# A change to a kernel

A Trainium2 kernel in raw Bass. Each change is traced through the code before it is run; then its result is given, and at the end why.

## The inputs

From the reference program:

~~~python
kernel_name = 'mk_vit_tower_cls_d2_tok_img1024_r4_7c70e9'
~~~

The reference program's inputs, by name, type and shape:

~~~text
x: float32 [32, 3, 96, 96]
cls_tok: float32 [1, 1, 256]
L0_tok_W: float32 [256, 768]
L0_tok_b: float32 [256]
L0_tok_cls_token: float32 [1, 1, 256]
L0_tok_pos_embed: float32 [1, 37, 256]
L0_attn_Wq: float32 [256, 256]
L0_attn_Wk: float32 [256, 256]
L0_attn_Wv: float32 [256, 256]
L0_attn_Wo: float32 [256, 256]
L0_ffn_w_gate: float32 [8, 256]
L0_ffn_w_in: float32 [8, 1024, 256]
L0_ffn_w_out: float32 [8, 256, 1024]
L1_attn_Wq: float32 [256, 256]
L1_attn_bq: float32 [256]
L1_attn_Wk: float32 [256, 256]
L1_attn_bk: float32 [256]
L1_attn_Wv: float32 [128, 256]
L1_attn_bv: float32 [128]
L1_attn_Wqv: float32 [512, 256]
L1_attn_bqv: float32 [512]
L1_attn_Ws: float32 [1, 48]
L1_attn_bs: float32 [1]
L1_attn_Wf: float32 [256, 256]
L1_attn_bf: float32 [256]
L1_attn_Wr1: float32 [512, 256]
L1_attn_br1: float32 [512]
L1_attn_Wr2: float32 [256, 512]
L1_attn_br2: float32 [256]
L1_attn_g1: float32 [256]
L1_attn_b1: float32 [256]
L1_attn_g2: float32 [256]
L1_attn_b2: float32 [256]
L1_ffn_W_fc: float32 [1024, 256]
L1_ffn_ln_w: float32 [1024]
L1_ffn_ln_b: float32 [1024]
L1_ffn_W_proj: float32 [256, 1024]
~~~

## The kernel

This version passes the check below. Parts that the changes do not touch are left out, as marked.

~~~python
from contextlib import ExitStack
import numpy as np
import concourse.bass as bass
from concourse import mybir
F32 = mybir.dt.float32
F32R = mybir.dt.float32r
BF16 = mybir.dt.bfloat16
ALU = mybir.AluOpType
ACT = mybir.ActivationFunctionType
AX = mybir.AxisListType.X
B, IMG, PATCH, CIN = 32, 96, 16, 3
D, H, HD, E, HID = 256, 16, 16, 8, 1024
S = (IMG // PATCH) ** 2 + 2
G = 3
R = G * S
T = -(-B // G)
LAST_SKIP = (G * T - B) * S
P = 128
NP = CIN * PATCH * PATCH // P
DC = D // P
HC = HID // P
RK = 8
QK = 32
HF = H // 2
VW = RK * HD
VE = VW + RK + 1
EPS = 1e-5
LOG_ZERO = -30000.0
MASKED = -1e30
SCALE = HD ** -0.5
CI, CH, CB, CT, CC, CS, CK, CM = np.cumsum([0, P, HF, G, E * E, HD, HD, 4]).tolist()
CW = CM + HF * S
G1, B1, G2, B2, BQ, BK, BR1, LNB, BQV, WSQ = np.cumsum([0, 2, 2, 2, 2, 2, 2, 4, HC, 4]).tolist()
VC = WSQ + 1
TOK, POS, BV, BF, BR2, WSO, BS = np.cumsum([0, D, D, VW, D, D, HD]).tolist()
RW = BS + 1
A_P, A_QKV, A_O, A_END = np.cumsum([0, NP * D, DC * 3 * D, DC * D]).tolist()
W2 = VW + RK + H
C_QK, C_V, C_G, C_F, C_R1, C_R2, C_END = np.cumsum([0, DC * 2 * D, DC * W2, DC * E, DC * D, DC * 2 * D, 4 * D]).tolist()
CHUNK = C_END // E
PV_GROUPS = [(0, 3), (3, 3), (6, 3), (9, 3), (12, 2), (14, 2)]
GS = 12
MS = 11
def constants():
# ... lines 45 to 55 left out
    c[:, CM:] = np.tile(np.where(np.arange(S)[None, :] > (p % S)[:, None], MASKED, 0.0), (1, HF))
    return c
def stand(eng, passed):
    eng.sem_inc(passed, 1)
def since(eng, sem, value):
    if not isinstance(value, int) or value > 0:
        eng.wait_ge(sem, value)
def vit_tower(nc, x_tiles, consts, vectors, rows, w_a, w_c, wqv, w_in, w_out, fc, proj, lnw, out):
    with ExitStack() as ctx:
        def sb(name, shape, dt=F32):
            return ctx.enter_context(nc.sbuf_tensor(name, shape, dt))
        def sems(names):
            return [ctx.enter_context(nc.semaphore(n)) for n in names.split()]
# ... lines 69 to 129 left out
        bk = [ctx.enter_context(nc.psum_tensor(f"bank{i}", [P, 512], F32)) for i in range(3)]
        score = ctx.enter_context(nc.psum_tensor("score", [P, 2, 512], F32))
        tb = [ctx.enter_context(nc.psum_tensor(f"tb{i}", [P, 512], F32)) for i in range(2)]
        bz = ctx.enter_context(nc.psum_tensor("bz", [P, 512], F32))
# ... lines 134 to 152 left out
        def norm_place(name, at):
            stat, rstd, normed = sems(f"{name}_stat {name}_rstd {name}_normed")
            return dict(stat=stat, rstd=rstd, normed=normed, at=small[:, at * 20:(at + 1) * 20])
        def turn_place(name):
            mm, hi, lo = sems(f"{name}_mm {name}_hi {name}_lo")
            return dict(mm=mm, hi=hi, lo=lo)
        nA, n1, n2, n3, n4 = (norm_place(f"norm{i}", i) for i in range(5))
        nD = norm_place("normD", 5)
        tA, tO, t1, t2, t3, t4, tD = (turn_place(n) for n in ("xT", "oT", "c1T", "c2T", "attT", "c3T", "dT"))
        aff2, aff4 = sems("aff2 aff4")
# ... lines 163 to 165 left out
        def _(sp):
# ... lines 167 to 174 left out
            def load_expert(e):
                sp.dma_start(ebuf[:, 0, :], w_in[e]).then_inc(expert_in, 16)
                sp.dma_start(ebuf[:, 1, :], w_out[e]).then_inc(expert_in, 16)
            def load_x(t):
                sp.wait_ge(x_split, 2 * t)
                sp.dma_start(x_raw[:], x_tiles[t]).then_inc(x_in, 16)
# ... lines 181 to 184 left out
            load_x(1)
            with sp.Fori(1, E) as t:
                load_x(t + 1)
                sp.wait_ge(combined, t)
# ... lines 189 to 192 left out
            sp.dma_start(ebuf[:, 0, :], fc).then_inc(fc_in, 16)
            sp.dma_start(ebuf[:, 1, :], proj).then_inc(fc_in, 16)
            sp.wait_ge(s_mm, 2 * T)
            sp.dma_start(lnwt[0:R], lnw).then_inc(lnw_in, 16)
            with sp.Fori(0, T - 1) as t:
                sp.wait_ge(done, t + 1)
                sp.dma_start(out[bass.ds(t * R, R), :], h[0:R, t, :]).then_inc(stored, 16)
            sp.wait_ge(done, T)
            sp.dma_start(out[B * S - (R - LAST_SKIP):B * S, :], h[LAST_SKIP:R, T - 1, :]).then_inc(stored, 16)
            sp.wait_ge(stored, 16 * T)
        @block.gpsimd
        def _(gp):
            gp.memset(half[:], -0.5).then_inc(init, 1)
            gp.memset(ones[:], 1.0).then_inc(init, 1)
            gp.memset(q_exp[:], 0.0).then_inc(init, 1)
            gp.memset(v0[:], 1.0).then_inc(init, 1)
            gp.memset(v1[:], 1.0).then_inc(init, 1)
            def split_x(t):
                gp.wait_ge(x_in, 16 * (t + 1))
                since(gp, patch_mm, t)
                stand(gp, gp_passed)
                gp.tensor_copy(xs[:, 0, :], x_raw[:]).then_inc(x_split, 1)
                gp.wait_ge(x_split, 2 * t + 1)
                gp.tensor_tensor(xs[:, 1, :], x_raw[:], xs[:, 0, :].bitcast(F32), ALU.subtract).then_inc(x_split, 1)
            def rstd(n, t, sem=None):
                gp.wait_ge(n["stat"], 3 * t + 3)
                gp.tensor_tensor(n["at"][0:R, 9:10], n["at"][0:R, 8:9], half[0:R], ALU.pow).then_inc(n["rstd"], 1)
            def a_step(t, split=True):
                rstd(nA, t)
                if split:
                    split_x(t + 1)
                gp.wait_ge(roped_parts, 3 * t + 3)
                since(gp, qkT_mm, t)
                gp.tensor_tensor(rq[0:R], rc[0:R], rs[0:R], ALU.add).then_inc(roped, 1)
            split_x(0)
            a_step(0)
            gp.wait_ge(wc_in, 16)
            gp.wait_ge(prep, 5)
            with gp.Fori(1, E + 1) as t:
                a_step(t)
                part = bass.ds((t - 1) * CHUNK, CHUNK)
                gp.tensor_copy(wc[:, 0, part], raw[:, part]).then_inc(wc_split, 1)
                gp.wait_ge(wc_split, 2 * t - 1)
                gp.tensor_tensor(wc[:, 1, part], raw[:, part], wc[:, 0, part].bitcast(F32), ALU.subtract).then_inc(wc_split, 1)
            a_step(E + 1)
            a_step(E + 2, False)
            def c1(t):
                rstd(n1, t)
            def c2(t):
                rstd(n2, t)
                gp.wait_ge(n2["normed"], t + 1)
                gp.tensor_tensor(x1b[0:R, t, :], x1[0:R], row[0:R, BF:BF + D], ALU.add).then_inc(x1_kept, 1)
                rstd(n3, t)
            def c3(t):
                rstd(n4, t)
                gp.wait_ge(n4["normed"], t + 1)
                gp.tensor_tensor(r2[0:R], r2[0:R], row[0:R, BR2:BR2 + D], ALU.add).then_inc(h_r2, 1)
                gp.wait_ge(h_r2, 2 * t + 1)
                gp.tensor_tensor(h[0:R, t, :], h[0:R, t, :], r2[0:R], ALU.add).then_inc(h_r2, 1)
            c1(0)
            c2(0)
            c1(1)
            with gp.Fori(2, T) as t:
                c2(t - 1)
                c1(t)
                c3(t - 2)
            c2(T - 1)
            c3(T - 2)
            c3(T - 1)
            def d2(t):
                gp.wait_ge(g_stat, 4 * t + 4)
                gp.tensor_tensor(th[0:R, 7:8], th[0:R, 6:7], half[0:R], ALU.pow).then_inc(g_rstd, 1)
                gp.wait_ge(nD["normed"], t + 1)
                gp.tensor_tensor(h[0:R, t, :], h[0:R, t, :], bw[0:R], ALU.add).then_inc(hb_ready, 1)
            rstd(nD, 0)
            gp.wait_ge(bw_ready, 1)
            with gp.Fori(1, T) as t:
                rstd(nD, t)
                d2(t - 1)
            d2(T - 1)
        @block.scalar
        def _(act):
            for i, (a, b, s) in enumerate(((A_P, A_QKV, wp_in), (A_QKV, A_O, wqkv_in), (A_O, A_END, wo_in))):
                act.wait_ge(s, 16)
                act.activation(wa[:, 0, a:b], raw[:, a:b], ACT.Copy).then_inc(wa_hi, 1)
            def turn_hi(tp, xh, src, t, free=None):
                act.wait_ge(tp["mm"], t + 1)
                if free:
                    since(act, *free)
                act.activation(xh[:], src, ACT.Copy).then_inc(tp["hi"], 1)
            def two(x):
                return x.rearrange("p (c r) -> p c r", c=DC)
            def affine_hi(tp, aff, xh, t, free):
                act.wait_ge(aff, 2 * t + 2)
                since(act, *free)
                act.activation(xh[:], y2[:], ACT.Copy).then_inc(tp["hi"], 1)
            def a1_x(t):
                turn_hi(tA, xth[0], two(bk[0][:, 256:256 + 2 * R]), t, (qkv_mm, t))
            def a1_v(t):
                act.wait_ge(qkv_mm, t + 1)
                since(act, pv0_mm, t)
                act.activation(v0[0:R, :, 0:HD], bk[2][0:R, 0:D].rearrange("p (h d) -> p h d", h=H),
                               ACT.Copy).then_inc(v0_ready, 1)
            def a1_q(t):
                act.wait_ge(qkT_mm, t + 1)
                since(act, s_mm, t)
                for f in range(2):
                    act.activation(qd(f),
                                   bk[2][:, f * R:(f + 1) * R].rearrange("p (b s) -> p b s", b=G),
                                   ACT.Copy).then_inc(q_ready, 1)
            def qd(f):
                return q_exp[:, f, :, 0:S]
            def softmax_exp(n):
                act.wait_ge(shifted, 2 * n + 2)
                since(act, pt_mm, 4 * n)
                for b in range(G):
                    act.activation(p_exp[0:R, :, b * S:(b + 1) * S], sc[0:R], ACT.Exp,
                                   bias=cst[0:R, CB + b:CB + b + 1], scale=SCALE).then_inc(exps, 1)
            def pt_out(n, free):
                for g in (0, 2):
                    act.wait_ge(pt_mm, 4 * n + g + 1)
                    if g == 0:
                        since(act, *free)
                    act.activation(pt[0:R, 4 * g:4 * g + 4, :], tb[0][0:R, 0:4 * R].rearrange("p (h r) -> p h r", h=4),
                                   ACT.Copy).then_inc(pt_act, 1)
            def a2_o(t):
                turn_hi(tO, xth[1], two(bk2(1)[:, 0:2 * R]), t, (wo_mm, t))
            def expert_hi(e):
                act.wait_ge(combined, e + 1)
                act.activation(we_h[:, :, e, :], bz[:].rearrange("p (m n) -> p m n", m=DC), ACT.Copy).then_inc(we_hi, 1)
            act.wait_ge(init, 5)
            act.wait_ge(cst_in, 16)
            act.wait_ge(vec_in, 16)
            a1_x(0)
            a1_v(0)
            a1_q(0)
            def a_step(t, expert):
                softmax_exp(t - 1)
                pt_out(t - 1, (pv0_mm, t - 1))
                a1_x(t)
                a1_v(t)
                a2_o(t - 1)
                if expert:
                    expert_hi(t - 1)
                a1_q(t)
            with act.Fori(1, E + 1) as t:
                a_step(t, True)
            a_step(E + 1, False)
            a_step(E + 2, False)
            softmax_exp(T - 1)
            pt_out(T - 1, (pv0_mm, T - 1))
            a2_o(T - 1)
            def c1_x(t):
                turn_hi(t1, xth[0], two(bk[0][:, 0:2 * R]), t, (moe_mm, 4 * t))
            def c1_gate(t):
                act.wait_ge(gate_step, GS * t + 3)
                act.activation(gl[0:R, 3, :], gl[0:R, 2, :], ACT.Exp).then_inc(gate_exp, 1)
            def c2_x(t):
                affine_hi(t2, aff2, xth[1], t, (kv1_mm, t))
            def c2_q(t):
                act.wait_ge(q1_mm, t + 1)
                for f in range(2):
                    act.activation(qd(f), tb[0][:, f * R:(f + 1) * R].rearrange("p (b s) -> p b s", b=G),
                                   ACT.Identity, bias=vec[:, BQ + f:BQ + f + 1]).then_inc(q_ready, 1)
            def c2_pt(t):
                if isinstance(t, int) and t == 0:
                    pt_out(T, (pv0_mm, T))
                else:
                    pt_out(t + T, (pv1_mm, 6 * t))
            def c2_pv(t):
                for g, (h0, k) in enumerate(PV_GROUPS):
                    act.wait_ge(pv1_mm, 6 * t + g + 1)
                    if g == 0:
                        since(act, mix_step, MS * t)
                    act.activation(o1[0:R, h0:h0 + k, :],
                                   score[0:R, g % 2, 0:k * VE].rearrange("p (h d) -> p h d", h=k), ACT.Copy).then_inc(pv1_out, 1)
            def c2_mix(t):
                act.wait_ge(mix_step, MS * t + 5)
                act.activation(mx[0:R, 1, :], mx[0:R, 0, :], ACT.Exp).then_inc(mix_exp, 1)
            def c3_att(t):
                turn_hi(t3, xth[2], two(bz[:, 0:2 * R]), t, (wr1_mm, t))
            def c3_x(t):
                affine_hi(t4, aff4, xth[2], t, (wf_mm, t + 1))
            def c3_relu(t):
                act.wait_ge(relu_32, 4 * t + 4)
                since(act, wr2_mm, t)
                act.activation(rh[:], r32.rearrange("p (j r) -> p j r", j=4), ACT.Copy).then_inc(relu_hi, 1)
            def c_step(t, one, two_, three):
                if two_:
                    c2_x(t - 1)
                if one:
                    c1_x(t)
                if three:
                    c3_att(t - 2)
                if two_:
                    c2_q(t - 1)
                if one:
                    c1_gate(t)
                if two_:
                    softmax_exp(t - 1 + T)
                if three:
                    c3_x(t - 2)
                if two_:
                    c2_pt(t - 1)
                if three:
                    c3_relu(t - 2)
                if two_:
                    c2_pv(t - 1)
                    c2_mix(t - 1)
            c_step(0, True, False, False)
            c_step(1, True, True, False)
            with act.Fori(2, T) as t:
                c_step(t, True, True, True)
            c_step(T, False, True, True)
            c_step(T + 1, False, False, True)
            def d1(t):
                turn_hi(tD, xth[0], two(bk[0][:, 0:2 * R]), t, (fc_mm, 2 * t))
            def d1_gelu(t):
                for q in range(2):
                    act.wait_ge(fc_mm, 2 * t + q + 1)
                    if q == 0:
                        since(act, gw_ready, t)
                    act.activation(gel[0:R, q * 512:(q + 1) * 512], bk[1 + q][0:R, :], ACT.Gelu).then_inc(gelu, 1)
            def d2_hi(t):
                for q in range(2):
                    act.wait_ge(gT_mm, 2 * t + q + 1)
                    if q == 0:
                        since(act, proj_mm, t)
                    act.activation(gth[:, 4 * q:4 * q + 4, :], score[:, q, 0:4 * R].rearrange("p (c r) -> p c r", c=4),
                                   ACT.Copy).then_inc(gT_hi, 1)
            d1(0)
            d1_gelu(0)
            with act.Fori(1, T) as t:
                d1(t)
                d2_hi(t - 1)
                d1_gelu(t)
            d2_hi(T - 1)
        @block.vector
        def _(dve):
            V = nc.vector
            def norm(n, src, dst, t, free=None):
                a = n["at"][0:R]
                stand(dve, dve_passed)
                V.bn_stats(a[:, 0:6], src).then_inc(n["stat"], 1)
                dve.wait_ge(n["stat"], 3 * t + 1)
                stand(dve, dve_passed)
                V.bn_aggr(a[:, 6:8], a[:, 0:6]).then_inc(n["stat"], 1)
                dve.wait_ge(n["stat"], 3 * t + 2)
                V.tensor_scalar(a[:, 8:9], a[:, 7:8], EPS, None, ALU.add).then_inc(n["stat"], 1)
                dve.wait_ge(n["rstd"], t + 1)
                if free:
                    since(dve, *free)
                V.tensor_scalar(dst, src, a[:, 6:7], a[:, 9:10], ALU.subtract, ALU.mult).then_inc(n["normed"], 1)
            def two(x):
                return x.rearrange("p (c r) -> p c r", c=DC)
            def turn_lo(tp, xh, xl, src, t):
                dve.wait_ge(tp["hi"], t + 1)
                V.tensor_tensor(xl[:], src, xh[:].bitcast(F32), ALU.subtract).then_inc(tp["lo"], 1)
            def affine_lo(tp, aff, xh, xl, src, g, b, t):
                dve.wait_ge(tp["mm"], t + 1)
                since(dve, tp["lo"], t)
                for c in range(DC):
                    V.tensor_scalar(y2[:, c, :], src[:, c, :], vec[:, g + c:g + c + 1], vec[:, b + c:b + c + 1],
                                    ALU.mult, ALU.add).then_inc(aff, 1)
                dve.wait_ge(aff, 2 * t + 2)
                dve.wait_ge(tp["hi"], t + 1)
                V.tensor_tensor(xl[:], y2[:], xh[:].bitcast(F32), ALU.subtract).then_inc(tp["lo"], 1)
            dve.wait_ge(init, 5)
            dve.wait_ge(row_in, 16)
            V.tensor_tensor(row[0:R, TOK:TOK + D], row[0:R, TOK:TOK + D], row[0:R, POS:POS + D], ALU.add).then_inc(table, 1)
            for i, (a, b) in enumerate(((A_P, A_QKV), (A_QKV, A_O), (A_O, A_END))):
# ... lines 464 to 468 left out
            def a1_embed(t):
                dve.wait_ge(patch_mm, t + 1)
                V.tensor_tensor(h[0:R, t, :], bk[0][0:R, 0:D], row[0:R, TOK:TOK + D], ALU.add).then_inc(embedded, 1)
                dve.wait_ge(embedded, t + 1)
                norm(nA, h[0:R, t, :], xn[0:R], t, (tA["mm"], t))
            def a1_x(t):
                turn_lo(tA, xth[0], xtl[0], two(bk[0][:, 256:256 + 2 * R]), t)
# ... lines 476 to 486 left out
            def a1_k(t):
                dve.wait_ge(qkT_mm, t + 1)
                since(dve, s_mm, t)
                for f in range(2):
                    kT = bk[1][:, f * R:(1 + f) * R].unsqueeze(1).broadcast_to([P, HF, R])
                    V.tensor_tensor(k_exp[:, f], kT, hmask, ALU.mult).then_inc(k_ready, 1)
# ... lines 493 to 502 left out
            def pt_out(n, free):
                for g in (1, 3):
                    dve.wait_ge(pt_mm, 4 * n + g + 1)
                    if g == 1:
                        since(dve, *free)
                    V.tensor_copy(pt[0:R, 4 * g:4 * g + 4, :],
                                  tb[1][0:R, 0:4 * R].rearrange("p (h r) -> p h r", h=4)).then_inc(pt_dve, 1)
            def a2_o(t):
                dve.wait_ge(pv0_mm, t + 1)
                o = score[0:R, 0, 0:H * (HD + 1)].rearrange("p (h d) -> p h d", h=H)
                V.reciprocal(rinv0[0:R], o[:, :, HD]).then_inc(rinv0_ready, 1)
                dve.wait_ge(rinv0_ready, t + 1)
                since(dve, tO["mm"], t)
                V.tensor_tensor(att[0:R].rearrange("p (h d) -> p h d", h=H), o[:, :, 0:HD],
                                rinv0[0:R].unsqueeze(2).broadcast_to([R, H, HD]), ALU.mult).then_inc(o_ready, 1)
            def a2_lo(t):
                turn_lo(tO, xth[1], xtl[1], two(bk2(1)[:, 0:2 * R]), t)
            def a2_res(t):
                dve.wait_ge(wo_mm, t + 1)
                V.tensor_tensor(h[0:R, t, :], bk2(1)[0:R, 256:512], h[0:R, t, :], ALU.add).then_inc(res0, 1)
            def expert_lo(e):
                dve.wait_ge(we_hi, e + 1)
                V.tensor_tensor(we_l[:, :, e, :], bz[:].rearrange("p (m n) -> p m n", m=DC),
                                we_h[:, :, e, :].bitcast(F32), ALU.subtract).then_inc(we_lo, 1)
# ... lines 527 to 531 left out
            dve.wait_ge(vec_in, 16)
            wv = raw[:, C_V:C_G].rearrange("p (c n) -> p c n", c=DC)
            tmp = p_exp[:].rearrange("p h r -> p (h r)")
            wso = row[:, WSO:WSO + HD].unsqueeze(1)
            for c in range(DC):
                V.tensor_tensor(tmp[:, c * VW:(c + 1) * VW].rearrange("p (r d) -> p r d", r=RK),
                                wv[:, c, 0:VW].rearrange("p (r d) -> p r d", r=RK), wso.broadcast_to([P, RK, HD]),
                                ALU.mult).then_inc(table, 1)
            V.tensor_tensor(tmp[:, 2 * VW:3 * VW].rearrange("p (r d) -> p r d", r=RK),
                            row[:, BV:BV + VW].rearrange("p (r d) -> p r d", r=RK), wso.broadcast_to([P, RK, HD]),
                            ALU.mult).then_inc(table, 1)
            dve.wait_ge(table, 6)
            V.tensor_reduce(wv[:, :, VW:VW + RK], tmp[:, 0:2 * VW].rearrange("p (c r d) -> p c r d", c=DC, r=RK),
                            AX, ALU.add).then_inc(prep, 1)
            V.tensor_reduce(vtab[:, VW:VW + RK], tmp[:, 2 * VW:3 * VW].rearrange("p (r d) -> p r d", r=RK),
                            AX, ALU.add).then_inc(prep, 1)
            V.tensor_copy(vtab[:, 0:VW], row[:, BV:BV + VW]).then_inc(prep, 1)
            bl = tmp[:, 3 * VW:3 * VW + 4]
            V.tensor_scalar(bl, cst[:, CK:CK + 4], vec[:, WSQ:WSQ + 1], float(QK) ** -0.5, ALU.mult, ALU.mult).then_inc(table, 1)
            dve.wait_ge(table, 7)
            for c in range(4):
                V.tensor_scalar(tmp[:, 3 * VW + 4 + 4 * c:3 * VW + 8 + 4 * c], bl, vec[:, BQV + c:BQV + c + 1], None,
                                ALU.mult).then_inc(table, 1)
            dve.wait_ge(prep_mm, 1)
            V.tensor_copy(wv[:, :, VW + RK:W2], bz[:, 0:2 * H].rearrange("p (c h) -> p c h", c=DC)).then_inc(prep, 1)
            V.tensor_scalar(cb[:], bz[:, 2 * H:3 * H], row[:, BS:BS + 1], None, ALU.add).then_inc(prep, 1)
            def a_step(t, expert):
                softmax_shift(t - 1)
                a1_embed(t)
                pt_out(t - 1, (pv0_mm, t - 1))
                a1_x(t)
                a2_o(t - 1)
                a1_rope(t)
                a2_lo(t - 1)
                if expert:
                    expert_lo(t - 1)
                a2_res(t - 1)
                a1_k(t)
            with dve.Fori(1, E + 1) as t:
                a_step(t, True)
            a_step(E + 1, False)
            a_step(E + 2, False)
            softmax_shift(T - 1)
            pt_out(T - 1, (pv0_mm, T - 1))
            a2_o(T - 1)
            a2_lo(T - 1)
            a2_res(T - 1)
            def c1_norm(t):
                dve.wait_ge(res0, t + 1)
                norm(n1, h[0:R, t, :], xn[0:R], t, (t1["mm"], t) if not isinstance(t, int) or t else (tA["mm"], T))
            def c1_x(t):
                turn_lo(t1, xth[0], xtl[0], two(bk[0][:, 0:2 * R]), t)
            def c1_gates(t):
                k = [GS * t]
                def step(ins):
                    k[0] = k[0] + 1
                    ins.then_inc(gate_step, 1)
                    dve.wait_ge(gate_step, k[0])
                g = gl[0:R]
                dve.wait_ge(gate_mm, t + 1)
                step(V.tensor_copy(g[:, 0, :], bk[0][0:R, 256:256 + E]))
                step(V.tensor_reduce(g[:, 1, 0:1], g[:, 0, :], AX, ALU.max))
                step(V.tensor_scalar(g[:, 2, :], g[:, 0, :], g[:, 1, 0:1], None, ALU.subtract))
                mine = g[:, 0, :].unsqueeze(2).broadcast_to([R, E, E])
                other = g[:, 0, :].unsqueeze(1).broadcast_to([R, E, E])
                before = cst[0:R, CT:CT + E * E].rearrange("p (a b) -> p a b", a=E)
                step(V.tensor_tensor(g8[0:R, 0], other, mine, ALU.is_gt))
                step(V.tensor_tensor(g8[0:R, 1], other, mine, ALU.is_equal))
                step(V.tensor_tensor(g8[0:R, 1], g8[0:R, 1], before, ALU.mult))
                step(V.tensor_tensor(g8[0:R, 0], g8[0:R, 0], g8[0:R, 1], ALU.add))
                step(V.tensor_reduce(g[:, 4, :], g8[0:R, 0], AX, ALU.add))
                dve.wait_ge(gate_exp, t + 1)
                step(V.scalar_tensor_tensor(g[:, 5, :], g[:, 4, :], 1.5, g[:, 3, :], ALU.is_lt, ALU.mult))
                step(V.tensor_reduce(g[:, 6, 0:1], g[:, 5, :], AX, ALU.add))
                step(V.reciprocal(g[:, 6, 1:2], g[:, 6, 0:1]))
                step(V.tensor_scalar(g[:, 7, :], g[:, 5, :], g[:, 6, 1:2], None, ALU.mult))
            def c1_acc(t, pairs):
                for p in pairs:
                    dve.wait_ge(moe_mm, 4 * t + p + 1)
                    for i in range(2):
                        e = 2 * p + i
                        since(dve, moe_acc, 8 * t + e)
                        V.scalar_tensor_tensor(h[0:R, t, :], bk[1 + p % 2][0:R, i * D:(i + 1) * D],
                                               gl[0:R, 7, e:e + 1], h[0:R, t, :], ALU.mult, ALU.add).then_inc(moe_acc, 1)
            def c2_norms(t):
                dve.wait_ge(moe_acc, 8 * t + 8)
                since(dve, x1_kept, t)
                norm(n2, h[0:R, t, :], x1[0:R], t)
                dve.wait_ge(n2["normed"], t + 1)
                norm(n3, x1[0:R], x2[0:R], t, (t2["mm"], t))
            def c2_x(t):
                affine_lo(t2, aff2, xth[1], xtl[1], two(tb[0][:, 0:2 * R]), G1, B1, t)
            def c2_k(t):
                dve.wait_ge(kv1_mm, t + 1)
                for f in range(2):
                    kT = tb[1][:, f * R:(1 + f) * R].unsqueeze(1).broadcast_to([P, HF, R])
                    V.scalar_tensor_tensor(k_exp[:, f], kT, vec[:, BK + f:BK + f + 1], hmask,
                                           ALU.add, ALU.mult).then_inc(k_ready, 1)
            def c2_v(t):
                since(dve, pv1_mm, 6 * t)
                since(dve, mix_step, MS * t)
                V.tensor_tensor(v1[0:R, 0:VE - 1], tb[1][0:R, 2 * R:2 * R + VE - 1], vtab[0:R], ALU.add).then_inc(v1_ready, 1)
                V.tensor_tensor(qvs[0:R], tb[1][0:R, 2 * R + VE - 1:2 * R + W2], cb[0:R], ALU.add).then_inc(v1_ready, 1)
            def c2_pt(t):
                if isinstance(t, int) and t == 0:
                    pt_out(T, (pv0_mm, T))
                else:
                    pt_out(t + T, (pv1_mm, 6 * t))
            def c2_mix(t):
                k = [MS * t]
                def step(ins):
                    k[0] = k[0] + 1
                    ins.then_inc(mix_step, 1)
                    dve.wait_ge(mix_step, k[0])
                def over(x):
                    return x.unsqueeze(2).broadcast_to([R, H, RK])
                c = mx[0:R, 0].rearrange("p (h r) -> p h r", h=H)
                ex = mx[0:R, 1].rearrange("p (h r) -> p h r", h=H)
                w = mx[0:R, 2].rearrange("p (h r) -> p h r", h=H)
                m = [mr[0:R, i] for i in range(3)]
                dve.wait_ge(pv1_out, 6 * t + 6)
                step(V.reciprocal(m[0], o1[0:R, :, VE - 1]))
                step(V.tensor_tensor(c, o1[0:R, :, VW:VW + RK], over(m[0]), ALU.mult))
                step(V.tensor_tensor(c, c, over(qvs[0:R]), ALU.add))
                step(V.tensor_reduce(m[1], c, AX, ALU.max))
                step(V.tensor_tensor(c, c, over(m[1]), ALU.subtract))
                dve.wait_ge(mix_exp, t + 1)
                step(V.tensor_reduce(m[1], ex, AX, ALU.add))
                step(V.reciprocal(m[2], m[1]))
                step(V.tensor_tensor(m[2], m[2], m[0], ALU.mult))
                step(V.tensor_tensor(w, ex, over(m[2]), ALU.mult))
                o = o1[0:R, :, 0:VW].rearrange("p h (r d) -> p h r d", r=RK)
                step(V.tensor_tensor(o, o, w.unsqueeze(3).broadcast_to([R, H, RK, HD]), ALU.mult))
                since(dve, t3["mm"], t)
                if isinstance(t, int) and t == 0:
                    dve.wait_ge(tO["mm"], T)
                step(V.tensor_reduce(att[0:R].rearrange("p (h d) -> p h d", h=H), o.rearrange("p h r d -> p h d r"), AX, ALU.add))
            def c3_att(t):
                turn_lo(t3, xth[2], xtl[2], two(bz[:, 0:2 * R]), t)
            def c3_r2(t):
                dve.wait_ge(wf_mm, t + 1)
                dve.wait_ge(x1_kept, t + 1)
                since(dve, h_r2, 2 * t)
                V.tensor_tensor(r2[0:R], bz[0:R, 256:512], x1b[0:R, t, :], ALU.add).then_inc(r2_ready, 1)
                dve.wait_ge(r2_ready, t + 1)
                norm(n4, r2[0:R], x3[0:R], t, (t4["mm"], t))
            def c3_x(t):
                affine_lo(t4, aff4, xth[2], xtl[2], two(bz[:, 0:2 * R]), G2, B2, t)
            def c3_relu(t):
                dve.wait_ge(wr1_mm, t + 1)
                for j in range(4):
                    V.tensor_scalar(r32[:, j * R:(j + 1) * R], bz[:, j * R:(j + 1) * R], vec[:, BR1 + j:BR1 + j + 1], 0.0,
                                    ALU.add, ALU.max).then_inc(relu_32, 1)
                dve.wait_ge(relu_32, 4 * t + 4)
                dve.wait_ge(relu_hi, t + 1)
                V.tensor_tensor(rl[:], r32.rearrange("p (j r) -> p j r", j=4), rh[:].bitcast(F32), ALU.subtract).then_inc(relu_lo, 1)
            def c3_res(t):
                dve.wait_ge(wr2_mm, t + 1)
                dve.wait_ge(h_r2, 2 * t + 2)
                V.tensor_tensor(h[0:R, t, :], bz[0:R, 0:D], h[0:R, t, :], ALU.add).then_inc(res1, 1)
            def c_step(t, one, two_, three):
                if two_:
                    c2_norms(t - 1)
                if one:
                    c1_norm(t)
                if two_:
                    c2_x(t - 1)
                if one:
                    c1_x(t)
                if three:
                    c3_att(t - 2)
                if two_:
                    c2_k(t - 1)
                    c2_v(t - 1)
                if one:
                    c1_gates(t)
                if two_:
                    softmax_shift(t - 1 + T)
                if three:
                    c3_r2(t - 2)
                if one:
                    c1_acc(t, (0, 1))
                if three:
                    c3_x(t - 2)
                if two_:
                    c2_pt(t - 1)
                if three:
                    c3_relu(t - 2)
                if one:
                    c1_acc(t, (2, 3))
                if three:
                    c3_res(t - 2)
                if two_:
                    c2_mix(t - 1)
            c_step(0, True, False, False)
            dve.wait_ge(fc_in, 32)
            for i in range(2):
                V.tensor_reduce(th[:, i:i + 1], ebuf[:, i, :], AX, ALU.add, apply_absolute_value=True).then_inc(tern, 1)
            dve.wait_ge(tern_mm, 1)
            V.tensor_scalar(th[:, 2:4], tb[0][:, 0:2], 0.5 / (D * HID), 0.5e-6, ALU.mult, ALU.add).then_inc(tern, 1)
            dve.wait_ge(tern, 3)
            V.tensor_scalar(th[:, 4:6], th[:, 2:4], -1.0, None, ALU.mult).then_inc(tern, 1)
            dve.wait_ge(tern, 4)
            dve.wait_ge(wo_mm, T)
            for i in range(2):
                V.tensor_scalar(wa[:, i, 0:HC * D], ebuf[:, i, :], th[:, 4 + i:5 + i], None, ALU.is_lt).then_inc(tern, 1)
            dve.wait_ge(tern, 6)
            for i in range(2):
                V.scalar_tensor_tensor(wa[:, i, 0:HC * D], ebuf[:, i, :], th[:, 2 + i:3 + i],
                                       wa[:, i, 0:HC * D].bitcast(F32), ALU.is_gt, ALU.subtract).then_inc(tern, 1)
            c_step(1, True, True, False)
            with dve.Fori(2, T) as t:
                c_step(t, True, True, True)
            c_step(T, False, True, True)
            c_step(T + 1, False, False, True)
            def d1_norm(t):
                dve.wait_ge(res1, t + 1)
                norm(nD, h[0:R, t, :], xn[0:R], t, (tD["mm"], t) if not isinstance(t, int) or t else (t1["mm"], T))
            def d1_x(t):
                turn_lo(tD, xth[0], xtl[0], two(bk[0][:, 0:2 * R]), t)
            def d2_norm(t):
                st = mx[0:R, 0, 0:12]
                for q in range(2):
                    dve.wait_ge(gelu, 2 * t + q + 1)
                    V.bn_stats(st[:, 6 * q:6 * q + 6], gel[0:R, q * 512:(q + 1) * 512]).then_inc(g_stat, 1)
                dve.wait_ge(g_stat, 4 * t + 2)
                stand(dve, dve_passed)
                V.bn_aggr(mr[0:R, 0, 0:2], st).then_inc(g_stat, 1)
                dve.wait_ge(g_stat, 4 * t + 3)
                since(dve, done, t)
                V.tensor_scalar(th[0:R, 6:7], mr[0:R, 0, 1:2], EPS, None, ALU.add).then_inc(g_stat, 1)
                since(dve, gT_mm, 2 * t)
                V.scalar_tensor_tensor(gw[0:R], gel[0:R], mr[0:R, 0, 0:1], lnwt[0:R], ALU.subtract, ALU.mult).then_inc(gw_ready, 1)
            def d2_lo(t):
                for q in range(2):
                    dve.wait_ge(gT_hi, 2 * t + q + 1)
                    V.tensor_tensor(gtl[:, 4 * q:4 * q + 4, :], score[:, q, 0:4 * R].rearrange("p (c r) -> p c r", c=4),
                                    gth[:, 4 * q:4 * q + 4, :].bitcast(F32), ALU.subtract).then_inc(gT_lo, 1)
            def d2_out(t):
                dve.wait_ge(proj_mm, t + 1)
                dve.wait_ge(hb_ready, t + 1)
                dve.wait_ge(g_rstd, t + 1)
                V.scalar_tensor_tensor(h[0:R, t, :], tb[0][0:R, 0:D], th[0:R, 7:8], h[0:R, t, :],
                                       ALU.mult, ALU.add).then_inc(done, 1)
            dve.wait_ge(pv1_mm, 6 * T)
            V.tensor_copy(pt[:, 0:HC, :], vec[:, LNB:LNB + HC].unsqueeze(2).broadcast_to([P, HC, R])).then_inc(tern, 1)
            dve.wait_ge(tern_mm, 2)
            V.tensor_copy(bw[0:R], tb[1][0:R, 0:D]).then_inc(bw_ready, 1)
            d1_norm(0)
            d1_x(0)
            dve.wait_ge(lnw_in, 16)
            with dve.Fori(1, T) as t:
                d1_norm(t)
                d2_norm(t - 1)
                d1_x(t)
                d2_lo(t - 1)
                d2_out(t - 1)
            d2_norm(T - 1)
            d2_lo(T - 1)
            d2_out(T - 1)
        @block.tensor
        def _(pe):
            def mm3(dst, lh, ll, rh_, rl_, first, last):
                pe.matmul(dst, lh, rh_, start=first, stop=False)
                pe.matmul(dst, lh, rl_, start=False, stop=False)
                return pe.matmul(dst, ll, rh_, start=False, stop=last)
            def product(dst, xh, xl, w, at, width, cols):
                a, b = cols
                for c in range(DC):
                    o = at + c * width
                    last = mm3(dst, xh[:, c, :], xl[:, c, :], w[:, 0, o + a:o + b], w[:, 1, o + a:o + b], c == 0, c == DC - 1)
                return last
            def turned(dst, x):
                for c in range(DC):
                    last = pe.transpose(dst[:, c * R:(c + 1) * R], x[0:R, c * P:(c + 1) * P], cst[0:R, CI:CI + R])
                return last
            def turn(tp, dst, x, ready, t):
                pe.wait_ge(ready, t + 1)
                turned(dst, x).then_inc(tp["mm"], 1)
            def a1_patch(t):
                pe.wait_ge(x_split, 2 * t + 2)
                since(pe, tA["lo"], t)
                for c in range(NP):
                    last = mm3(bk[0][0:R, 0:D], xs[:, 0, c * R:(c + 1) * R], xs[:, 1, c * R:(c + 1) * R],
                               wa[:, 0, A_P + c * D:A_P + (c + 1) * D], wa[:, 1, A_P + c * D:A_P + (c + 1) * D],
                               c == 0, c == NP - 1)
                last.then_inc(patch_mm, 1)
            def a1_x(t):
                turn(tA, bk[0][:, 256:256 + 2 * R], xn, nA["normed"], t)
            def a1_qkv(t):
                pe.wait_ge(tA["lo"], t + 1)
                since(pe, k_ready, 2 * t)
                since(pe, q_ready, 2 * t)
                product(bk[1][0:R, :], xth[0], xtl[0], wa, A_QKV, 3 * D, (0, 2 * D))
                product(bk[2][0:R, 0:D], xth[0], xtl[0], wa, A_QKV, 3 * D, (2 * D, 3 * D)).then_inc(qkv_mm, 1)
            def a1_qkT(t):
                pe.wait_ge(roped, t + 1)
                pe.wait_ge(v0_ready, t + 1)
                turned(bk[2][:, 0:2 * R], rq[:, 0:D])
                turned(bk[1][:, 0:2 * R], rq[:, D:2 * D]).then_inc(qkT_mm, 1)
            def scores(n, causal):
                pe.wait_ge(q_ready, 2 * n + 2)
                pe.wait_ge(k_ready, 2 * n + 2)
                for f in range(2):
                    dst = score[0:R, f, 0:HF * S]
                    if causal:
                        pe.matmul(dst, idb[0:R, 0:R], cmask[0:R], start=True, stop=False)
                    for b in range(G):
                        last = pe.matmul(dst, q_exp[:, f].rearrange("p b x -> p (b x)")[:, b * R:(b + 1) * R],
# ... lines 841 to 852 left out
            def a2_pv(t):
                pe.wait_ge(pt_act, 2 * t + 2)
                pe.wait_ge(pt_dve, 2 * t + 2)
                pe.wait_ge(v0_ready, t + 1)
                for i in range(H):
                    last = pe.matmul(score[0:R, 0, i * (HD + 1):(i + 1) * (HD + 1)], pt[0:R, i, :], v0[0:R, i, :],
                                     start=True, stop=True)
                last.then_inc(pv0_mm, 1)
            def a2_o(t):
                turn(tO, bk2(1)[:, 0:2 * R], att, o_ready, t)
            def a2_wo(t):
                pe.wait_ge(tO["lo"], t + 1)
                product(bk2(1)[0:R, 256:512], xth[1], xtl[1], wa, A_O, D, (0, D)).then_inc(wo_mm, 1)
            def combine(e, m):
                if m == 0:
                    pe.wait_ge(expert_in, 32 * e + 32)
                    since(pe, we_lo, e)
                for c in range(HC):
                    last = pe.matmul(bz[:, m * D:(m + 1) * D], ebuf[:, 0, c * D + m * P:c * D + (m + 1) * P],
                                     ebuf[:, 1, c * D:(c + 1) * D], start=(c == 0), stop=(c == HC - 1))
                if m == DC - 1:
                    last.then_inc(combined, 1)
            pe.wait_ge(wa_lo, 3)
            pe.wait_ge(cst_in, 16)
            pe.wait_ge(table, 3)
            pe.wait_ge(init, 5)
            a1_patch(0)
            a1_x(0)
            a1_qkv(0)
            a1_qkT(0)
            pe.wait_ge(wqv_in, 16)
            pe.wait_ge(table, 11)
            tmp = p_exp[:].rearrange("p h r -> p (h r)")
            for c in range(4):
                for m in range(DC):
                    pe.matmul(bz[:, m * H + 4 * c:m * H + 4 * c + 4], ptf[:, c * D + m * P:c * D + (m + 1) * P],
                              tmp[:, 3 * VW:3 * VW + 4], start=True, stop=True)
                last = pe.matmul(bz[:, 2 * H + 4 * c:2 * H + 4 * c + 4], ones[:],
                                 tmp[:, 3 * VW + 4 + 4 * c:3 * VW + 8 + 4 * c], start=True, stop=True)
            last.then_inc(prep_mm, 1)
            pe.wait_ge(prep, 5)
            def a_step(t, expert):
                scores(t - 1, True)
                a1_patch(t)
                if expert:
                    combine(t - 1, 0)
                turn_p(t - 1)
                a1_x(t)
                a2_pv(t - 1)
                a1_qkv(t)
                a2_o(t - 1)
                if expert:
                    combine(t - 1, 1)
                a2_wo(t - 1)
                a1_qkT(t)
            with pe.Fori(1, E + 1) as t:
                a_step(t, True)
            a_step(E + 1, False)
            a_step(E + 2, False)
            scores(T - 1, True)
            turn_p(T - 1)
            a2_pv(T - 1)
            a2_o(T - 1)
            a2_wo(T - 1)
            def c1_x(t):
                turn(t1, bk[0][:, 0:2 * R], xn, n1["normed"], t)
            def c1_gate(t):
                pe.wait_ge(t1["lo"], t + 1)
                product(bk[0][0:R, 256:256 + E], xth[0], xtl[0], wc, C_G, E, (0, E)).then_inc(gate_mm, 1)
            def c1_moe(t, pairs):
                for p in pairs:
                    if p >= 2:
                        pe.wait_ge(moe_acc, 8 * t + 2 * (p - 1))
                    for c in range(DC):
                        last = mm3(bk[1 + p % 2][0:R, :], xth[0][:, c, :], xtl[0][:, c, :],
                                   we_h[:, c, 2 * p:2 * p + 2, :].rearrange("p e d -> p (e d)"),
                                   we_l[:, c, 2 * p:2 * p + 2, :].rearrange("p e d -> p (e d)"), c == 0, c == DC - 1)
                    last.then_inc(moe_mm, 1)
            def c2_x(t):
                since(pe, pt_act, 2 * (t + T))
                since(pe, pt_dve, 2 * (t + T))
                turn(t2, tb[0][:, 0:2 * R], x2, n3["normed"], t)
            def c2_qkv(t):
                pe.wait_ge(t2["lo"], t + 1)
                for j in range(4):
                    for c in range(DC):
                        o = C_QK + c * 2 * D + j * P
                        last = mm3(tb[j // 2][:, j % 2 * R:(j % 2 + 1) * R], wc[:, 0, o:o + P], wc[:, 1, o:o + P],
                                   xth[1][:, c, :], xtl[1][:, c, :], c == 0, c == DC - 1)
                    if j == 1:
                        last.then_inc(q1_mm, 1)
                product(tb[1][0:R, 2 * R:2 * R + W2], xth[1], xtl[1], wc, C_V, W2, (0, W2)).then_inc(kv1_mm, 1)
            def c2_pv(t):
                pe.wait_ge(pt_act, 2 * (t + T) + 2)
                pe.wait_ge(pt_dve, 2 * (t + T) + 2)
                pe.wait_ge(v1_ready, 2 * t + 2)
                for g, (h0, k) in enumerate(PV_GROUPS):
                    if g >= 2:
                        pe.wait_ge(pv1_out, 6 * t + g - 1)
                    for i in range(k):
                        last = pe.matmul(score[0:R, g % 2, i * VE:(i + 1) * VE], pt[0:R, h0 + i, :], v1[0:R, :],
                                         start=True, stop=True)
                    last.then_inc(pv1_mm, 1)
            def c3_att(t):
                since(pe, res1, t)
                pe.wait_ge(mix_step, MS * t + MS)
                turned(bz[:, 0:2 * R], att).then_inc(t3["mm"], 1)
            def c3_wf(t):
                pe.wait_ge(t3["lo"], t + 1)
                product(bz[0:R, 256:512], xth[2], xtl[2], wc, C_F, D, (0, D)).then_inc(wf_mm, 1)
            def c3_x(t):
                turn(t4, bz[:, 0:2 * R], x3, n4["normed"], t)
# ... lines 965 to 972 left out
            def c3_r2(t):
                pe.wait_ge(relu_lo, t + 1)
                for j in range(4):
                    o = C_R2 + j * D
                    last = mm3(bz[0:R, 0:D], rh[:, j, :], rl[:, j, :], wc[:, 0, o:o + D], wc[:, 1, o:o + D], j == 0, j == 3)
                last.then_inc(wr2_mm, 1)
            def c_step(t, one, two_, three):
                if two_:
                    c2_x(t - 1)
                if one:
                    c1_x(t)
                if three:
                    c3_att(t - 2)
                if two_:
                    c2_qkv(t - 1)
                if one:
                    c1_gate(t)
                if three:
                    c3_wf(t - 2)
                if one:
                    c1_moe(t, (0,))
                if two_:
                    scores(t - 1 + T, False)
                if one:
                    c1_moe(t, (1,))
                if three:
                    c3_x(t - 2)
                if three:
                    c3_r1(t - 2)
                if two_:
                    turn_p(t - 1 + T)
                if one:
                    c1_moe(t, (2, 3))
                if three:
                    c3_r2(t - 2)
                if two_:
                    c2_pv(t - 1)
            pe.wait_ge(wc_split, 2 * E)
            c_step(0, True, False, False)
            pe.wait_ge(tern, 2)
            pe.wait_ge(pt_act, 2 * T)
            pe.matmul(tb[0][:, 0:2], ones[:], th[:, 0:2], start=True, stop=True).then_inc(tern_mm, 1)
            pe.wait_ge(tern, 3)
            c_step(1, True, True, False)
            with pe.Fori(2, T) as t:
                c_step(t, True, True, True)
            c_step(T, False, True, True)
            c_step(T + 1, False, False, True)
            pe.wait_ge(tern, 9)
            for c in range(HC):
                last = pe.matmul(tb[1][0:R, 0:D], pt[:, c, :], projt[:, c, :].bitcast(F32), start=(c == 0), stop=(c == HC - 1))
            last.then_inc(tern_mm, 1)
            def d1_x(t):
                turn(tD, bk[0][:, 0:2 * R], xn, nD["normed"], t)
            def d1_fc(t):
                pe.wait_ge(tD["lo"], t + 1)
                since(pe, gelu, 2 * t)
                for q in range(2):
                    for c in range(DC):
                        w = fct[:, c, q * 512:(q + 1) * 512]
                        pe.matmul(bk[1 + q][0:R, :], xth[0][:, c, :], w, start=(c == 0), stop=False)
                        last = pe.matmul(bk[1 + q][0:R, :], xtl[0][:, c, :], w, start=False, stop=(c == DC - 1))
                    last.then_inc(fc_mm, 1)
            def d2_turn(t):
                pe.wait_ge(gw_ready, t + 1)
                since(pe, gT_lo, 2 * t)
                for q in range(2):
                    for c in range(4):
                        k = 4 * q + c
                        last = pe.transpose(score[:, q, c * R:(c + 1) * R], gw[0:R, k * P:(k + 1) * P], cst[0:R, CI:CI + R])
                    last.then_inc(gT_mm, 1)
            def d2_proj(t):
                pe.wait_ge(gT_lo, 2 * t + 2)
                since(pe, done, t)
                for c in range(HC):
                    pe.matmul(tb[0][0:R, 0:D], gth[:, c, :], projt[:, c, :], start=(c == 0), stop=False)
                    last = pe.matmul(tb[0][0:R, 0:D], gtl[:, c, :], projt[:, c, :], start=False, stop=(c == HC - 1))
                last.then_inc(proj_mm, 1)
            d1_x(0)
            d1_fc(0)
            with pe.Fori(1, T) as t:
                d1_x(t)
                d2_turn(t - 1)
                d1_fc(t)
                d2_proj(t - 1)
            d2_turn(T - 1)
            d2_proj(T - 1)
def lay_out(i):
    f = np.float32
    a = {k: np.asarray(v) for k, v in i.items()}
    n = IMG // PATCH
    def chunks(w, c):
        return w.reshape(c, P, -1).transpose(1, 0, 2).reshape(P, -1)
    def column(v, c):
        return v.reshape(c, P).T
    x = a["x"].reshape(B, CIN, n, PATCH, n, PATCH).transpose(1, 3, 5, 0, 2, 4).reshape(NP, P, B, n * n)
    xt = np.zeros((T, P, NP, G, S), f)
    for t in range(T):
        b0 = min(G * t, B - G)
        xt[t, :, :, :, 2:] = x[:, :, b0:b0 + G].transpose(1, 0, 2, 3)
    rows = np.zeros((P, RW), f)
    tok = np.concatenate([a["cls_tok"].reshape(1, D), a["L0_tok_cls_token"].reshape(1, D),
                          np.broadcast_to(a["L0_tok_b"], (S - 2, D))], 0)
    pos = np.concatenate([np.zeros((1, D), f), a["L0_tok_pos_embed"].reshape(S - 1, D)], 0)
    rows[:R, TOK:TOK + D] = np.tile(tok, (G, 1))
    rows[:R, POS:POS + D] = np.tile(pos, (G, 1))
    ws = a["L1_attn_Ws"].reshape(-1)
    for at, v in ((BV, a["L1_attn_bv"]), (BF, a["L1_attn_bf"]), (BR2, a["L1_attn_br2"]), (WSO, ws[QK:]), (BS, a["L1_attn_bs"])):
        rows[:, at:at + v.size] = v
    vectors = np.concatenate(
        [column(a["L1_attn_g1"], 2), column(a["L1_attn_b1"], 2), column(a["L1_attn_g2"], 2), column(a["L1_attn_b2"], 2),
         column(a["L1_attn_bq"], 2), column(a["L1_attn_bk"], 2), column(a["L1_attn_br1"], 4), column(a["L1_ffn_ln_b"], HC),
         column(a["L1_attn_bqv"], 4), np.tile(ws[:QK], 4)[:, None]], 1)
    w_a = np.concatenate(
        [chunks(a["L0_tok_W"].T, NP), chunks(np.concatenate([a["L0_attn_Wq"].T, a["L0_attn_Wk"].T, a["L0_attn_Wv"].T], 1), DC),
         chunks(a["L0_attn_Wo"].T, DC)], 1)
    wv = np.concatenate([a["L1_attn_Wv"].T, np.zeros((D, W2 - VW), f)], 1)
    w_c = np.concatenate(
        [chunks(np.concatenate([a["L1_attn_Wq"].T, a["L1_attn_Wk"].T], 1), DC), chunks(wv, DC), chunks(a["L0_ffn_w_gate"].T, DC),
# ... lines 1092 to 1099 left out
def kernel(**inputs):
    import concourse.bacc as bacc
    from concourse.bass_utils import run_bass_kernel_spmd as run
    nc = bacc.Bacc("TRN2", target_bir_lowering=False, num_devices=1)
    arrays = {f"in_{k}": np.ascontiguousarray(v) for k, v in lay_out(inputs).items()}
    args = [nc.dram_tensor(k, v.shape, mybir.dt.from_np(v.dtype), kind="ExternalInput").ap() for k, v in arrays.items()]
    out = nc.dram_tensor("out_0", (B * S, D), F32, kind="ExternalOutput").ap()
# ... lines 1107 to 1110 left out
~~~

## The check

Each version is built for the chip and then run in the instruction-level simulator with its race detector on. The run must end, and the outputs must be finite and agree with the reference within bounds. A version can fail by a data race, a semaphore race, a deadlock, NaN or inf, wrong values, a read of memory that it has not written, or a refusal by the build. The simulator fills memory that was never written with NaN and refuses most reads of bytes that still belong to an earlier tile. The race detector takes semaphore waits and drains, with what follows from them, as order. Queue order serves between TensorE's matmuls and transposes, except in the row-tile case below; on another engine it does not order a compute instruction's write after an earlier compute instruction's read, whatever the distance. It also counts as data races, when nothing orders them, two engines on one PSUM bank and 32-partition quadrant, reads included; two matmuls from different row tiles of one tiling mode into one bank and quadrant; and two Pool instructions in which different Q7 cores both read or both write the same 16 partitions, the cores being counted from each operand's start partition. A wait on an engine's compute instruction covers its earlier compute instructions. Most reads of SBUF or PSUM bytes last written under another tensor's name are refused, padding included.

## Change 1, to the kernel above

~~~diff
--- before.py
+++ after.py
@@ -228,12 +228,15 @@
             a_step(0)
             gp.wait_ge(wc_in, 16)
             gp.wait_ge(prep, 5)
-            with gp.Fori(1, E + 1) as t:
+            def a_step_wc(t):
                 a_step(t)
                 part = bass.ds((t - 1) * CHUNK, CHUNK)
                 gp.tensor_copy(wc[:, 0, part], raw[:, part]).then_inc(wc_split, 1)
                 gp.wait_ge(wc_split, 2 * t - 1)
                 gp.tensor_tensor(wc[:, 1, part], raw[:, part], wc[:, 0, part].bitcast(F32), ALU.subtract).then_inc(wc_split, 1)
+            a_step_wc(1)
+            with gp.Fori(2, E + 1) as t:
+                a_step_wc(t)
             a_step(E + 1)
             a_step(E + 2, False)
             def c1(t):
@@ -252,7 +255,10 @@
             c1(0)
             c2(0)
             c1(1)
-            with gp.Fori(2, T) as t:
+            c2(1)
+            c1(2)
+            c3(0)
+            with gp.Fori(3, T) as t:
                 c2(t - 1)
                 c1(t)
                 c3(t - 2)
@@ -266,7 +272,9 @@
                 gp.tensor_tensor(h[0:R, t, :], h[0:R, t, :], bw[0:R], ALU.add).then_inc(hb_ready, 1)
             rstd(nD, 0)
             gp.wait_ge(bw_ready, 1)
-            with gp.Fori(1, T) as t:
+            rstd(nD, 1)
+            d2(0)
+            with gp.Fori(2, T) as t:
                 rstd(nD, t)
                 d2(t - 1)
             d2(T - 1)
@@ -335,7 +343,8 @@
                 if expert:
                     expert_hi(t - 1)
                 a1_q(t)
-            with act.Fori(1, E + 1) as t:
+            a_step(1, True)
+            with act.Fori(2, E + 1) as t:
                 a_step(t, True)
             a_step(E + 1, False)
             a_step(E + 2, False)
@@ -401,7 +410,8 @@
                     c2_mix(t - 1)
             c_step(0, True, False, False)
             c_step(1, True, True, False)
-            with act.Fori(2, T) as t:
+            c_step(2, True, True, True)
+            with act.Fori(3, T) as t:
                 c_step(t, True, True, True)
             c_step(T, False, True, True)
             c_step(T + 1, False, False, True)
@@ -422,7 +432,10 @@
                                    ACT.Copy).then_inc(gT_hi, 1)
             d1(0)
             d1_gelu(0)
-            with act.Fori(1, T) as t:
+            d1(1)
+            d2_hi(0)
+            d1_gelu(1)
+            with act.Fori(2, T) as t:
                 d1(t)
                 d2_hi(t - 1)
                 d1_gelu(t)
@@ -567,7 +580,8 @@
                     expert_lo(t - 1)
                 a2_res(t - 1)
                 a1_k(t)
-            with dve.Fori(1, E + 1) as t:
+            a_step(1, True)
+            with dve.Fori(2, E + 1) as t:
                 a_step(t, True)
             a_step(E + 1, False)
             a_step(E + 2, False)
@@ -740,7 +754,8 @@
                 V.scalar_tensor_tensor(wa[:, i, 0:HC * D], ebuf[:, i, :], th[:, 2 + i:3 + i],
                                        wa[:, i, 0:HC * D].bitcast(F32), ALU.is_gt, ALU.subtract).then_inc(tern, 1)
             c_step(1, True, True, False)
-            with dve.Fori(2, T) as t:
+            c_step(2, True, True, True)
+            with dve.Fori(3, T) as t:
                 c_step(t, True, True, True)
             c_step(T, False, True, True)
             c_step(T + 1, False, False, True)
@@ -780,7 +795,12 @@
             d1_norm(0)
             d1_x(0)
             dve.wait_ge(lnw_in, 16)
-            with dve.Fori(1, T) as t:
+            d1_norm(1)
+            d2_norm(0)
+            d1_x(1)
+            d2_lo(0)
+            d2_out(0)
+            with dve.Fori(2, T) as t:
                 d1_norm(t)
                 d2_norm(t - 1)
                 d1_x(t)
@@ -905,7 +925,8 @@
                     combine(t - 1, 1)
                 a2_wo(t - 1)
                 a1_qkT(t)
-            with pe.Fori(1, E + 1) as t:
+            a_step(1, True)
+            with pe.Fori(2, E + 1) as t:
                 a_step(t, True)
             a_step(E + 1, False)
             a_step(E + 2, False)
@@ -1014,7 +1035,8 @@
             pe.matmul(tb[0][:, 0:2], ones[:], th[:, 0:2], start=True, stop=True).then_inc(tern_mm, 1)
             pe.wait_ge(tern, 3)
             c_step(1, True, True, False)
-            with pe.Fori(2, T) as t:
+            c_step(2, True, True, True)
+            with pe.Fori(3, T) as t:
                 c_step(t, True, True, True)
             c_step(T, False, True, True)
             c_step(T + 1, False, False, True)
@@ -1050,7 +1072,11 @@
                 last.then_inc(proj_mm, 1)
             d1_x(0)
             d1_fc(0)
-            with pe.Fori(1, T) as t:
+            d1_x(1)
+            d2_turn(0)
+            d1_fc(1)
+            d2_proj(0)
+            with pe.Fori(2, T) as t:
                 d1_x(t)
                 d2_turn(t - 1)
                 d1_fc(t)
~~~

### Trace

1. Hunks, in order. 
 - Pool phase A: the loop body is named `a_step_wc`, called with 1, then `Fori(2, E + 1)`. It touches `wc`, `raw`, `wc_split`, `rq`, `xs`. 
 - Pool phase C: `c2(1)`, `c1(2)`, `c3(0)` printed before `Fori(3, T)`. 
 - Pool phase D: `rstd(nD, 1)`, `d2(0)` before `Fori(2, T)`. 
 - Scalar: `a_step(1, True)`, `c_step(2, ...)`, and `d1(1)`, `d2_hi(0)`, `d1_gelu(1)` taken out of their loops. 
 - Vector: the same for `a_step`, `c_step`, and `d1_norm(1)`, `d2_norm(0)`, `d1_x(1)`, `d2_lo(0)`, `d2_out(0)`. 
 - Tensor: the same for `a_step`, `c_step`, and `d1_x(1)`, `d2_turn(0)`, `d1_fc(1)`, `d2_proj(0)`. 
 The sync engine's loops are untouched. No tensor, bank or semaphore is added.

2. Trip counts. `T = -(-32 // 3)` = 11 and `E` = 8. Phase A before: t = 1..8 in the loop, then 9 and 10. After: 1, then 2..8, then 9 and 10. Phase C before: 2..10 in the loop; after: 2, then 3..10. Phase D before: 1..10; after: 1, then 2..10. Every engine keeps each index exactly once, in rising order. Sync keeps `Fori(1, E)` with `load_x(t + 1)`, so `x_in` reaches the same totals.

3. Order inside the peeled copies. Pool C loop body is `c2(t - 1)`, `c1(t)`, `c3(t - 2)`; at t = 2 that is `c2(1)`, `c1(2)`, `c3(0)`, as printed. Pool D body at t = 1 is `rstd(nD, 1)`, `d2(0)`: matches. Scalar D body at t = 1 is `d1(1)`, `d2_hi(0)`, `d1_gelu(1)`: matches. Vector D body at t = 1: `d1_norm(1)`, `d2_norm(0)`, `d1_x(1)`, `d2_lo(0)`, `d2_out(0)`, in the body's order. Tensor D: `d1_x(1)`, `d2_turn(0)`, `d1_fc(1)`, `d2_proj(0)`, again equal. Swapped or omitted calls are therefore excluded.

4. Does a Python integer take another branch than the loop variable did? `since` skips an integer that is 0 or less. In peeled `a_step(1, True)` this drops `since(act, pt_mm, 0)`, `since(act, pv0_mm, 0)`, `since(dve, tO["mm"], 0)`, `since(pe, we_lo, 0)` and `since(act, wo_mm, 0)`. The loop form waited for a value of at least 0 in these places, which is met from the start and orders nothing. In `c_step(2, ...)` it drops `since(pe, res1, 0)`, `since(act, wr1_mm, 0)`, `since(act, wr2_mm, 0)`, `since(dve, h_r2, 0)` and the zero waits on t3 and t4. No real order is lost.

5. The explicit type tests. `c1_norm(2)`: `not isinstance(t, int) or t` gives 2, true, so `(t1["mm"], 2)`, as the loop chose. `d1_norm(1)`: 1 is true, so `(tD["mm"], 1)`, not `(t1["mm"], T)`. `c2_pt(1)` on both engines: an integer but not 0, so `pt_out(12, (pv1_mm, 6))`, as the loop form gave. `c2_mix(1)`: the extra `dve.wait_ge(tO["mm"], T)` belongs to t = 0 only, which still runs in `c_step(1, ...)`. Each test resolves as before.

6. Pool's `a_step_wc(1)` by hand: `a_step(1)` waits nA stat 6 and increments rstd to 2. `split_x(2)` waits `x_in` 48 and `patch_mm` 2, raises `x_split` to 5, waits `2 * 2 + 1` = 5, then to 6. `roped_parts` 6 and `qkT_mm` 1 follow. `part` is `bass.ds(0, CHUNK)`. C_END is 1024 + 304 + 16 + 512 + 1024 + 1024 = 3904, so CHUNK is 488, and columns 0..487 are copied. `wc_split` becomes 1, the wait asks `2 * 1 - 1` = 1, then it becomes 2. The loop at t = 2 takes 488..975 and waits 3; at t = 5 it starts at 1952 and waits 9; at t = 8 it takes 3416..3903 and waits 15. The final count is 16, what `pe.wait_ge(wc_split, 2 * E)` asks.

7. Does sync's `x_raw` load for tile 2 still find its increments? `load_x(2)` at sync t = 1 waits `x_split` 4, delivered by `split_x(1)` in `a_step(0)`. Pool then waits `x_in` 48, and the third load supplies it. Tensor's peeled `a1_patch(1)` waits `x_split` 4, available, and raises `patch_mm` to 2, which frees `split_x(2)`. No cycle forms.

8. Expert trip e = 0. `combine(0, 0)` waits `expert_in` 32; `combine(0, 1)` raises `combined` to 1; scalar `expert_hi(0)` waits 1 and writes `we_h[:, :, 0, :]`; vector `expert_lo(0)` waits `we_hi` 1 and raises `we_lo` to 1. At loop trip t = 2, `since(pe, we_lo, 1)` guards `bz`. An integer index drops one dimension and leaves `[P, DC, D]` against `bz` as `p m n`, a legal three-dimensional operand. `h[0:R, t, :]` is already used with both an integer and a loop variable against two-dimensional operands, in `a1_embed(0)` and in the loop.

9. Counter helpers that start from a base. `c1_gates(2)` has `k = [24]`; its steps wait 25..36, and scalar waits `12 * 2 + 3` = 27. Counting starts at 24 after tiles 0 and 1. `c2_mix(1)` starts at 11; its fifth step is 16, matched by scalar's `MS * 1 + 5`, and its last is 22, matched later by tensor's `c3_att(1)`. The loop at t = 3 begins gates at 36. These agree.

10. Phase D boundary: `d2_norm(0)` raises `g_stat` 1, 2, 3, 4 and waits 2 and 3; Pool `d2(0)` waits 4, then nD normed 1, and raises `hb_ready` to 1. `d2_out(0)` waits `proj_mm` 1, `hb_ready` 1, `g_rstd` 1 and raises `done` to 1. Loop trip t = 2 calls `d2_norm(1)`, waiting 6 and 7, with `since(dve, done, 1)` protecting `th[:, 6:7]`. Tensor `d2_proj(1)` waits `done` 1 before `tb[0]` is rewritten. At t = 10 the wait is `done` 9. The closing calls for T - 1 are untouched.

11. PSUM sharing: `bk[1]` under peeled `d1_fc(1)` waits `gelu` 2, from `d1_gelu(0)`, so scalar reads have ended. `score` under `d2_turn(0)` has `since(pe, gT_lo, 0)` skipped, but in the old loop it was equally a zero wait; `gw_ready` 1 stems from vector after `gelu` 2, and scalar's earlier `c2_pv` reads precede that on a completed chain. The order of completed increments is unchanged.

12. The bodies of a1_rope, softmax_shift, scores, turn_p, c3_r1 and the elided middle of c2_pv are partly unseen; a type test hidden there cannot be judged.

13. Weighing: the executed sequence per engine, its addresses and its counts are the same as before, with only zero waits dropped. The riskiest new form is the static `wc[:, 0, part]` write in `a_step_wc(1)`, closed by `gp.wait_ge(wc_split, 2 * t - 1)` giving 1. The forecast is that the version passes.

Verdict before the run: it passes the check (chance of passing: 95 in 100).

### Result

The version passed the check.

## Why change 1 passed

A near version deadlocked:

~~~text
DeadlockException: Deadlock detected!
simulate(): machine quiescent with 28 timeline(s) still parked — deadlock:
  core 0 I-1968: parked on SemWait { wait: SyncWait { sync_type: semaphore, id: 197, ant_name: Some("normD_rstd"), wait_mode: sem_ge_imm, wait_value: Some(2), wait_reg: None }, receive_overhead_ns: 11 }
  core 0 I-338: parked on SemWait { wait: SyncWait { sync_type: semaphore, id: 196, ant_name: Some("normD_stat"), wait_mode: sem_ge_reg, wait_value: None, wait_reg: Some("Pool_tmp_335") }, receive_overhead_ns: 35 }
[cut]
~~~

From that version to this one:

~~~diff
--- before.py
+++ after.py
@@ -273,5 +273,5 @@
             rstd(nD, 0)
             gp.wait_ge(bw_ready, 1)
-            rstd(nD, t)
+            rstd(nD, 1)
             d2(0)
             with gp.Fori(2, T) as t:
~~~

The change prints loop trips out by hand, so each copied call needs the literal index where the body had `t`. The easiest place to slip is Pool's last phase. There `rstd(nD, 1)` stands after `with gp.Fori(3, T) as t:` has closed and before `with gp.Fori(2, T) as t:` opens. The name `t` is still bound there in Python, so a leftover `t` builds without complaint.

`rstd` waits `3 * t + 3` on `n["stat"]`. With 1 that is 6, and vector's `d1_norm(0)` and `d1_norm(1)` supply 3 each. Pool then makes the second `normD_rstd` increment, which `d1_norm(1)` awaits through `dve.wait_ge(n["rstd"], t + 1)`.

The near version had `rstd(nD, t)`. Its message shows I-338 parked on `normD_stat` with `wait_reg` `Pool_tmp_335`, a register where this version has a constant. I-1968 is parked on `normD_rstd` for 2, likely vector in `d1_norm(1)`. The register's value is not printed. Any index of 2 or more asks at least 9, while vector has given 6 and stops. The leftover index of the closed loop is likely 10 or 11, asking 33 or 36.

The rule comes from the code and Python scoping: a peeled call takes its own trip number. The message shows the outcome of breaking it. Elsewhere order, indices and counts match the loops, and `since` drops only waits for 0. A chip run is not run.

The trace in hindsight. Step 3 decided it: it matched Pool's printed copy at t = 1, `rstd(nD, 1)`, `d2(0)`, against the loop body. Step 10 counted other waits of that phase but left out the `normD_stat` wait, which is 3 * 1 + 3 = 6.

Step 4 is false in "the zero waits on t3 and t4". In `c_step(2, ...)` the t3 wait comes from `c2_mix(1)`, `since(dve, t3["mm"], t)` with 1, and it is kept. The zero waits are on t4 alone, among these two. Its conclusion stands.

Step 13 named the `wc` write as riskiest; the near run points to the Pool `nD` call instead. Step 12 is false about `c2_pv`: it has no elided middle, and both scalar's and tensor's bodies are printed in full. Step 12 left the other bodies, which are unseen, open; the pass shows no fault from them in the simulator.

To carry over. When loop trips are peeled by hand, check that every copied call has the literal trip number, above all where an earlier loop's variable of the same name is still bound, and recount the wait that the index forms.
